# A change to a kernel

A Trainium2 kernel in raw Bass. Each change is traced through the code before it is run; then its result is given, and at the end why.

## The inputs

From the reference program:

~~~python
kernel_name = 'mk_flamingo_gated_d1_seqx_r4_2591c2'
~~~

The reference program's inputs, by name, type and shape:

~~~text
x: float32 [16, 256, 256]
ctx_1024: float32 [16, 256, 256]
g_xattn: float32 [1]
g_ffn: float32 [1]
L0_xattn_Wq: float32 [256, 256]
L0_xattn_bq: float32 [256]
L0_xattn_Wk: float32 [256, 256]
L0_xattn_bk: float32 [256]
L0_xattn_Wv: float32 [256, 256]
L0_xattn_bv: float32 [256]
L0_xattn_Wo: float32 [256, 256]
L0_xattn_bo: float32 [256]
L0_ffn_Wr: float32 [256, 8]
L0_ffn_br: float32 [8]
L0_ffn_W1: float32 [8, 256, 1024]
L0_ffn_b1: float32 [8, 1024]
L0_ffn_W2: float32 [8, 1024, 256]
L0_ffn_b2: float32 [8, 256]
~~~

## The kernel

This version passes the check below. Parts that the changes do not touch are left out, as marked.

~~~python
from contextlib import ExitStack
import concourse.bass as bass
from concourse import mybir
ALU = mybir.AluOpType
ACT = mybir.ActivationFunctionType
AX = mybir.AxisListType
F32 = mybir.dt.float32
F16 = mybir.dt.float16
BF16 = mybir.dt.bfloat16
I32 = mybir.dt.int32
ds = bass.ds
P = 128
EPS = 1e-5
WSCALE = 256.0
HSCALE = 16.0
Q_TERM = [0, 0, 1, 1, 0, 2]
K_TERM = [0, 1, 0, 1, 2, 0]
NTERM = len(Q_TERM)
def flamingo(nc, x, ctx_in, g_xattn, g_ffn, Wq, bq, Wk, bk, Wv, bv, Wo, bo, Wr, br, W1, b1, W2, b2, out):
    NB, L, D = x.shape
    E, _, H = W1.shape
    NH, DH = 16, D // 16
    C = L // P
    M = D // P
    HC = H // P
    T = NB * L
    NI = T // P
    SUB = 2
    TS = SUB * P
    NT = (2 * T + E * (TS - 1)) // TS
    NS = NT * SUB
# ... lines 32 to 36 left out
    with ctx:
        def sem(name):
            return ctx.enter_context(nc.semaphore(name))
# ... lines 40 to 42 left out
        def sb(name, shape, dt, at=None):
            size = 1
            for s in shape[1:]:
                size *= s
            size *= 2 if dt in (F16, BF16) else 4
            size = -(-size // 32) * 32
            where = cursor if at is None else at
            t = nc.alloc_sbuf_tensor_at(name, shape, dt, offset=where[0])
            where[0] += size
            return t
# ... lines 53 to 56 left out
        ident = sb("ident", [P, P], F32)
# ... lines 58 to 61 left out
        gate1 = sb("gate1", [P, NI], F32)
        gate2 = sb("gate2", [P, NI], F32)
        tanh_x = sb("tanh_x", [P, 1], F32)
        tanh_f = sb("tanh_f", [P, 1], F32)
        slot_token = sb("slot_token", [P, NS], I32)
        slot_dest = sb("slot_dest", [P, NS], I32)
        tile_expert = sb("tile_expert", [1, NT], I32)
        W_KEPT = 6
        wall_at = cursor[0]
        wall = sb("wall", [P, E, 2, 2, M * H], F16)
        over = [cursor[0] - (E - W_KEPT) * 2 * 2 * M * H * 2]
        late = [cursor[0]]
        A = over
# ... lines 75 to 86 left out
        wq = sb("wq", [P, M, D], F32, A)
        wk = sb("wk", [P, M, D], F32, A)
        wv = sb("wv", [P, M, D], F32, A)
        assert A[0] >= late[0]
        wo = sb("wo", [P, M, D], F32, A)
        wr = sb("wr", [P, M, E], F32, A)
        out_bias = sb("out_bias", [P, D], F32, A)
        bo_b = sb("bo_b", [P, D], F32, A)
# ... lines 95 to 105 left out
        negmax = sb("negmax", [P, C, NH], F32, A)
# ... lines 107 to 109 left out
        cn = sb("cn", [P, C, D], F32, A)
        cT = sb("cT", [P, M, L], F32, A)
        xres = sb("xres", [P, C, D], F32, A)
        x1b = sb("x1b", [P, C, D], F32, A)
        xn2b = sb("xn2b", [P, C, D], F32, A)
        wst_at = A[0]
        wst = [sb(f"wst{i}", [P, M * H // 2], F32, A) for i in range(2)]
        assert A[0] <= nc.sbuf_usable_end, (A[0], nc.sbuf_usable_end)
        R = late
        b2_b = sb("b2_b", [P, E, D], F32, R)
        x1_all = sb("x1_all", [P, NI, D], F32, R)
        B0 = [R[0]]
        iota_e = sb("iota_e", [P, E], F32, B0)
        iota_b = sb("iota_b", [P, P], F32, B0)
        iota_h = sb("iota_h", [P, P], F16, B0)
        unused_row = sb("unused_row", [P, NS], F32, B0)
        tok_val = sb("tok_val", [P, NI], F32, B0)
        tok_neg = sb("tok_neg", [P, NI], F32, B0)
        t3 = sb("t3", [P, NI, E], F32, B0)
        oh1 = sb("oh1", [P, NI, E], F32, B0)
        oh2 = sb("oh2", [P, NI, E], F32, B0)
        picked = sb("picked", [P, NI, E], BF16, B0)
        masked = sb("masked", [P, NI, E], F32, B0)
        totals = sb("totals", [P, E, NI], F32, B0)
        before = sb("before", [P, E, NI], F32, B0)
        onesf = sb("onesf", [P, E * NI], F32, B0)
        best1 = sb("best1", [P, NI], F32, B0)
        best2 = sb("best2", [P, NI], F32, B0)
        index = sb("index", [P, NI], F32, B0)
        gexp = sb("gexp", [P, NI], F32, B0)
        e_end = sb("e_end", [P, E + 1], F32, B0)
        e_cnt = sb("e_cnt", [P, E], F32, B0)
        e_int = sb("e_int", [P, E], I32, B0)
        e_tiles = sb("e_tiles", [P, E], F32, B0)
        t_end = sb("t_end", [P, E + 1], F32, B0)
        e_off = sb("e_off", [P, E], F32, B0)
        slot = sb("slot", [P, 2, NI], F32, B0)
        slot_i = sb("slot_i", [P, 2, NI], I32, B0)
        slot_t = sb("slot_t", [P, 2, NI], I32, B0)
        slot_col = sb("slot_col", [P, 2, NI], F32, B0)
        slot_row = sb("slot_row", [P, 2, NI], F32, B0)
        NHOT = 16
        hot_row = sb("hot_row", [P, NHOT, P], F16, B0)
        hot_col = sb("hot_col", [P, NHOT, NS], F16, B0)
        tval = sb("tval", [P, 2, NS], F32, B0)
        tsum = sb("tsum", [P, NS], F32, B0)
# ... lines 156 to 173 stand in the diff
        y2b = [sb(f"y2b{i}", [P, DT, D], F32, D0) for i in range(NI // DT)]
        assert D0[0] <= over_at, D0[0]
        banks = ctx.enter_context(nc.psum_tensor("banks", [P, 8, 512], F32))
        def bank(i):
            return banks[:, i, :]
# ... lines 179 to 206 left out
        av_mm, av_evac = sem("av_mm"), sem("av_evac")
        tok_done, cn_ready = sem("tok_done"), sem("cn_ready")
        cT_done, cT_evac, o_done = sem("cT_done"), sem("cT_evac"), sem("o_done")
        xb_ready, x1_ready, xn2_ready = sem("xb_ready"), sem("x1_ready"), sem("xn2_ready")
        x1_stored, xn2_stored = sem("x1_stored"), sem("xn2_stored")
# ... lines 212 to 223 stand in the diff
        picked_ready, rank_done = sem("picked_ready"), sem("rank_done")
        hot_ready, hot_used, lists_ready = sem("hot_ready"), sem("hot_used"), sem("lists_ready")
        idx_ready, dest_ready = sem("idx_ready"), sem("dest_ready")
        xg_full = [sem(f"xg_full{i}") for i in range(2)]
        gT_done, xh_ready, xl_ready = sem("gT_done"), sem("xh_ready"), sem("xl_ready")
# ... lines 229 to 236 left out
        def hold(eng, s, v):
            eng.wait_ge(s, v)
            if not isinstance(v, int):
                eng.sem_inc(passed, 1)
        def wait(eng, s, v):
            if isinstance(v, int) and v <= 0:
                return
            hold(eng, s, v) if eng.engine in HOLDS else eng.wait_ge(s, v)
# ... lines 245 to 252 left out
        assert NB // 2 - 2 == W_KEPT
        def tiles(eng, step, extra, chain=None, per_step=0):
            laps = (NT - 1) // 2 - 1
# ... lines 256 to 264 left out
            for j in range(2 * laps, NT + extra):
                step(j, j // 2, j % 2)
        def there(j, ahead=0):
            return not isinstance(j, int) or 0 <= j + ahead < NT
        def weight_at(e, w, part, a, b):
            return wall[:, ds(e, 1), w, part, a:b].rearrange("p e n -> p (e n)")
        LATE = [(e, w, half) for e in range(W_KEPT, E) for w in range(2) for half in range(2)]
        HALF = M * H // 2
        def weight_rows(e, w, half):
            if w == 0:
                return W1[e, half * P:(half + 1) * P, :]
            return W2[e, half * H // 2:(half + 1) * H // 2, :].rearrange("(c p) n -> p c n", p=P)
        def stage_view(buf, w):
            return buf[:, :] if w == 0 else buf[:, :].rearrange("p (c n) -> p c n", n=D)
        block = ctx.enter_context(nc.Block())
        @block.sync
        def _(sp):
# ... lines 282 to 286 left out
            def store_part(n, par, name):
                src, cut_, stored, full = (kparts, k_split, k_stored, ks_full) if name == "k" else (qparts, q_split, q_stored, qs_full)
                wait(sp, full, 16 * NTERM * (n - 1))
                hold(sp, cut_, n + 1)
                sp.dma_start(part_d[name][par].rearrange("s (m p) t -> p s m t", p=P), src[:]).then_inc(stored, 16)
            def load_part(n, par, name):
                terms, stored, dst, full = (K_TERM, k_stored, ks, ks_full) if name == "k" else (Q_TERM, q_stored, qs, qs_full)
# ... lines 294 to 311 left out
            for dst, w in ((wq, Wq), (wk, Wk), (wv, Wv), (wo, Wo), (wr, Wr)):
                sp.dma_start(dst[:], w.rearrange("(m p) n -> p m n", p=P)).then_inc(consts, 16)
            for i, b in enumerate((bq, bk, bv)):
                sp.dma_start(oT[E * HC + i * M:E * HC + (i + 1) * M, 0, 0:P], b.rearrange("(m p) -> m p", p=P)).then_inc(consts, 16)
            sp.dma_start(bo_b[:], bo.partition_broadcast(P)).then_inc(consts, 16)
            sp.dma_start(br_b[:], br.partition_broadcast(P)).then_inc(consts, 16)
            sp.dma_start(oT[0:E * HC, 0, 0:P], b1.rearrange("e (c p) -> (e c) p", p=P)).then_inc(consts, 16)
# ... lines 319 to 322 left out
            def body(t, par, weights, ahead):
# ... lines 324 to 330 left out
                if weights:
                    for w in range(2):
                        e = t - 1
                        wait(sp, w_lo[w], 2 * (t - 1) + par)
# ... lines 335 to 338 left out
                        sp.dma_start(stage_view(wst[w], w), src).then_inc(w_full[w], 16)
# ... lines 340 to 356 left out
            for i, (e, w, half) in enumerate(LATE):
# ... lines 358 to 360 left out
                if i == 1:
                    results(NB - 1)
                    hold(sp, lg_evac, NB)
                    hold(sp, x1_stored, 16 * NB)
                    hold(sp, xn2_stored, 16 * NB)
                    sp.dma_start(b2_b[:].rearrange("p e d -> p (e d)"), b2.rearrange("e d -> (e d)").partition_broadcast(P)).then_inc(b2_full, 16)
                if i >= 2:
                    hold(sp, late_lo, i - 1)
                sp.dma_start(stage_view(wst[i % 2], w), weight_rows(e, w, half)).then_inc(late_full[i % 2], 16)
            sp.dma_start(x1_all[:], x1_d.rearrange("(i p) d -> p i d", p=P)).then_inc(x1_full, 16)
            hold(sp, y_sent[0], 16 * SUB * ((NT + 1) // 2))
            hold(sp, y_sent[1], 16 * SUB * (NT // 2))
# ... lines 373 to 375 left out
            hold(sp, out_sent, 16 * (NI // DT))
        @block.gpsimd
        def _(pool):
            chain = [0, 0]
            def link(ins):
                chain[0] += 1
                ins.then_inc(pool_chain, 1)
                hold(pool, pool_chain, chain[0] + chain[1])
# ... lines 384 to 386 left out
            nc.gpsimd.memset(ident[:], 0.0)
# ... lines 388 to 390 left out
            hold(pool, pool_const, 1)
            for i in range(2):
                nc.gpsimd.memset(vaug[i][:, :, :, DH:DH + 1], 1.0)
            nc.gpsimd.affine_select(out=ident[:], in_=ident[:], compare_op=ALU.not_equal, fill=1.0, base=0,
# ... lines 395 to 397 left out
            def cut(src, dst):
                link(nc.gpsimd.tensor_tensor(rest[:], src[:], dst[:, 0], ALU.subtract))
                link(nc.gpsimd.tensor_copy(dst[:, 1], rest[:]))
                return nc.gpsimd.tensor_tensor(dst[:, 2], rest[:], dst[:, 1], ALU.subtract)
            def inverse_root(n, which):
                hold(pool, var_ready[which], n + 1)
                nc.gpsimd.tensor_tensor(rstd[which][:], var_eps[which][:], minus_half[:], ALU.pow).then_inc(rstd_ready[which], 1)
            def cut_k(n):
                hold(pool, k_evac, n + 1)
                wait(pool, q_split, n)
                cut(yk, kparts).then_inc(k_split, 1)
            def cut_q(n):
                hold(pool, q_evac, n + 1)
                hold(pool, k_split, n + 1)
                cut(yq, qparts).then_inc(q_split, 1)
            def residual(n):
                hold(pool, xres_full, 16 * (n + 1))
                if isinstance(n, int) and n == 0:
                    hold(pool, obias_ready, 1)
                nc.gpsimd.tensor_tensor(xres[:], xres[:], out_bias[:].unsqueeze(1).broadcast_to([P, C, D]),
                                        ALU.add).then_inc(xb_ready, 1)
            hold(pool, pool_ready, 1)
            inverse_root(0, 0)
            inverse_root(1, 0)
            cut_k(0)
            cut_q(0)
            def body(t, par, weights, ahead):
                n = 2 * t + par
                post = not isinstance(n, int) or n > 0
                if ahead:
                    cut_k(n + 1)
                if post:
# ... lines 430 to 436 stand in the diff
            PER_BODY = 4
            body(0, 0, False, 2)
            body(0, 1, False, 2)
            with pool.Fori(1, NB // 2 - 1) as t:
                chain[1] = (t - 1) * (2 * PER_BODY)
# ... lines 442 to 444 left out
                assert chain[0] == was + 2 * PER_BODY
# ... lines 446 to 449 left out
            inverse_root(NB - 1, 1)
            hold(pool, lg_evac, NB)
            hold(pool, x1_stored, 16 * NB)
            hold(pool, xn2_stored, 16 * NB)
            nc.gpsimd.iota(iota_e[:], [[1, E]], base=-E, channel_multiplier=0, allow_small_or_imprecise_dtypes=True)
            nc.gpsimd.iota(iota_b[:], [[1, P]], base=0, channel_multiplier=0, allow_small_or_imprecise_dtypes=True)
            nc.gpsimd.iota(iota_h[:], [[1, P]], base=0, channel_multiplier=0, allow_small_or_imprecise_dtypes=True)
            nc.gpsimd.iota(unused_row[:], [[P, NS]], base=2 * T - T // 2, channel_multiplier=1, allow_small_or_imprecise_dtypes=True)
# ... lines 458 to 464 stand in the diff
                hold(pool, idx_ready, j + 1)
                wait(pool, gT_done, j - 1)
                for s in range(SUB):
                    nc.gpsimd.indirect_dma_start(xg[par][:, s, :], None, xn2_d,
                                                 bass.IndirectOffsetOnAxis(gather_idx[par][:, s:s + 1], 0)).then_inc(xg_full[par], 16)
            def destinations(j, lap, par):
                wait(pool, y_sent[par], 16 * SUB * lap)
                nc.gpsimd.tensor_copy(dest_idx[par][:], slot_dest[:, ds(j * SUB, SUB)]).then_inc(dest_ready, 1)
                hold(pool, dest_ready, j + 1)
            def scatter(j, par, s):
                hold(pool, y_ready, SUB * j + s + 1)
                nc.gpsimd.indirect_dma_start(y_d, bass.IndirectOffsetOnAxis(dest_idx[par][:, s:s + 1], 0),
# ... lines 477 to 482 stand in the diff
                if there(j, -2):
                    scatter(j - 2, i, 1)
                if there(j, -1):
                    destinations(j - 1, t + (i - 1) // 2, 1 - i)
# ... lines 487 to 489 left out
        def _(act):
            act.dma_start(tanh_x[:], g_xattn.partition_broadcast(P)).then_inc(tanh_ready, 16)
            act.dma_start(tanh_f[:], g_ffn.partition_broadcast(P)).then_inc(tanh_ready, 16)
            act.wait_ge(tanh_ready, 32)
            nc.scalar.activation(tanh_x[:], tanh_x[:], ACT.Tanh).then_inc(tanh_ready, 1)
            nc.scalar.activation(tanh_f[:], tanh_f[:], ACT.Tanh).then_inc(tanh_ready, 1)
            act.wait_ge(b1t_done, 1)
            nc.scalar.activation(bias_col[:].rearrange("p i m -> p (i m)"), banks[:, 7, E * HC:E * HC + 3 * M], ACT.Copy).then_inc(biases_ready, 1)
            nc.scalar.activation(b1_col[:], banks[:, 7, 0:E * HC], ACT.Copy, scale=HSCALE).then_inc(biases_ready, 1)
            act.wait_ge(biases_ready, 1)
            act.wait_ge(pool_ready, 1)
            for m in range(M):
                ins = nc.scalar.activation(probs[0][:, m, 0:P], ident[:], ACT.Identity, bias=bias_col[:, 2, m:m + 1], scale=0.0)
            ins.then_inc(bvcol_ready, 1)
            def norm_T(n):
                act.wait_ge(xT_done, n + 1)
                wait(act, q_done, n)
                nc.scalar.activation(xnT[:].rearrange("p m t -> p (m t)"), bank(1), ACT.Copy).then_inc(xT_evac, 1)
            def context_T(n):
                act.wait_ge(ctxT_done, n + 1)
                wait(act, v_done, n)
                nc.scalar.activation(ctxT[:].rearrange("p m t -> p (m t)"), bank(0), ACT.Copy).then_inc(ctxT_evac, 1)
            def biased(n, which, src, done, split, stored, dst, parts_, evac):
# ... lines 513 to 515 left out
                for m in range(M):
                    nc.scalar.activation(dst[:, m, :], banks[:, src, m * L:(m + 1) * L], ACT.Identity,
                                         bias=bias_col[:, which, m:m + 1])
                for m in range(M):
                    ins = nc.scalar.activation(parts_[:, 0, m, :], banks[:, src, m * L:(m + 1) * L], ACT.Identity,
                                               bias=bias_col[:, which, m:m + 1])
                ins.then_inc(evac, 1)
            def values(n, par):
                act.wait_ge(v_done, n + 1)
                wait(act, av_mm, 8 * (n - 1))
                for c in range(C):
                    ins = nc.scalar.activation(vaug[par][:, c, :, 0:DH], banks[:, 2, c * D:(c + 1) * D].rearrange("p (h d) -> p h d", d=DH), ACT.Copy)
# ... lines 528 to 532 left out
            def attended_T(n):
                act.wait_ge(cT_done, n + 1)
                wait(act, lg_done, n)
                nc.scalar.activation(cT[:].rearrange("p m t -> p (m t)"), bank(3), ACT.Copy).then_inc(cT_evac, 1)
            def norm2_T(n):
                act.wait_ge(x2T_done, n + 1)
                act.wait_ge(o_done, n + 1)
                nc.scalar.activation(cT[:].rearrange("p m t -> p (m t)"), bank(0), ACT.Copy).then_inc(x2T_evac, 1)
# ... lines 541 to 544 left out
            norm_T(1)
            def body(t, par, weights, ahead):
                n = 2 * t + par
                post = not isinstance(n, int) or n > 0
                def high(w):
# ... lines 550 to 555 stand in the diff
                    attended_T(n - 1)
                if weights:
                    high(0)
                    high(1)
                for v in range(8):
                    act.wait_ge(st_done, 8 * n + v + 1)
                    wait(act, av_mm, 8 * n + v - 1)
                    nc.scalar.activation(probs[v % 2][:].rearrange("p h t -> p (h t)"),
                                         banks[:, 2 + 2 * (v % 2):4 + 2 * (v % 2), :].rearrange("p b t -> p (b t)"),
                                         ACT.Exp, scale=float(DH) ** -0.5).then_inc(exp_done, 1)
                    if ahead == 2 and v == 1:
                        context_T(n + 2)
                    if ahead == 2 and v == 4:
                        norm_T(n + 2)
                    if post and v == 5:
                        norm2_T(n - 1)
            bodies(act, body)
            def late_high(i):
                e, w, half = LATE[i]
# ... lines 575 to 580 stand in the diff
            for i in range(1, 2):
                late_high(i)
            act.wait_ge(diff_ready, 1)
            nc.scalar.activation(gexp[:], gexp[:], ACT.Exp).then_inc(gexp_ready, 1)
            for i in range(2, len(LATE)):
                late_high(i)
            act.wait_ge(lists_ready, 3)
            def high_x(j, par):
                act.wait_ge(gT_done, j + 1)
                wait(act, h_done, 4 * (j - 1))
                nc.scalar.activation(xh[par][:].rearrange("p m t -> p (m t)"), bank(4 + par), ACT.Copy,
                                     scale=WSCALE).then_inc(xh_ready, 1)
            def relu(j, e, b):
                half = b // 2
                if b % 2 == 0:
                    wait(act, hl_ready, 2 * (j - 1) + half + 1)
                act.wait_ge(h_done, 4 * j + b + 1)
                for c in (2 * b, 2 * b + 1):
                    ins = nc.scalar.activation(hid[half][:, c % (HC // 2), :], banks[:, b, c % 2 * TS:(c % 2 + 1) * TS],
                                               ACT.Relu, bias=b1_col[:, ds(e * HC + c, 1)], scale=HSCALE / WSCALE / WSCALE)
                ins.then_inc(hid_ready, 1)
            def step(j, t, i):
                if there(j, 1):
                    e = act.value_load(tile_expert[0:1, ds(j + 1, 1)], min_val=0, max_val=E - 1)
# ... lines 605 to 613 left out
            e = act.value_load(tile_expert[0:1, 0:1], min_val=0, max_val=E - 1)
# ... lines 615 to 621 left out
        def _(dve):
            chain = [0, 0]
            def link(ins):
                chain[0] += 1
                ins.then_inc(dve_chain, 1)
                dve.wait_ge(dve_chain, chain[0] + chain[1])
# ... lines 628 to 630 left out
            link(nc.vector.tensor_tensor(out_bias[:], banks[:, 6, 0:D], bo_b[:], ALU.add))
            nc.vector.tensor_scalar(out_bias[:], out_bias[:], tanh_x[:], None, ALU.mult).then_inc(obias_ready, 1)
            def variance(src, which):
# ... lines 634 to 637 left out
                hold(dve, dve_chain, chain[0] + chain[1])
# ... lines 639 to 641 left out
                nc.vector.tensor_scalar(var_eps[which][:], mean_var[which][:, :, 1], EPS, None, ALU.add).then_inc(var_ready[which], 1)
            def normalize(n, src, dst, which, ready):
                dve.wait_ge(rstd_ready[which], n + 1)
                for c in range(C):
                    nc.vector.tensor_scalar(dst[:, c, :], src[:, c, :], mean_var[which][:, c, 0:1], rstd[which][:, c:c + 1],
                                            ALU.subtract, ALU.mult).then_inc(ready, 1)
# ... lines 648 to 653 left out
            def attended(n, c):
                dve.wait_ge(tok_done, 2 * n + c + 1)
                rows = bank(4 + c).rearrange("p (h w) -> p h w", w=32)
                link(nc.vector.reciprocal(recip[c][:].unsqueeze(2), rows[:, :, DH:DH + 1]))
                if c == 0:
                    wait(dve, cT_done, n)
                nc.vector.tensor_tensor(cn[:, c, :].rearrange("p (h d) -> p h d", d=DH), rows[:, :, 0:DH],
                                        recip[c][:].unsqueeze(2).broadcast_to([P, NH, DH]), ALU.mult).then_inc(cn_ready, 1)
            def residual(n):
# ... lines 663 to 665 left out
                for c in range(C):
                    nc.vector.scalar_tensor_tensor(out=x1b[:, c, :], in0=banks[:, 4, c * D:(c + 1) * D], scalar=tanh_x[:],
                                                   in1=xres[:, c, :], op0=ALU.mult, op1=ALU.add).then_inc(x1_ready, 1)
# ... lines 669 to 675 left out
            def router(n):
                dve.wait_ge(lg_done, n + 1)
                nc.vector.tensor_tensor(logits[:, ds(n * C, C), :], banks[:, 1, 0:C * E].rearrange("p (c e) -> p c e", e=E),
                                        br_b[:].unsqueeze(1).broadcast_to([P, C, E]), ALU.add).then_inc(lg_evac, 1)
            def reduce(n, u):
                hp, c = u // 2, u % 2
                dve.wait_ge(mx_done, 16 * n + u + 1)
                if u % 8 == 0:
                    wait(dve, nm_done, 2 * n - 1 + u // 8)
                nc.vector.tensor_reduce(negmax[:, c, 2 * hp:2 * hp + 2], bank(u % 2).rearrange("p (h k) -> p h k", k=L),
                                        AX.X, ALU.max, negate=True).then_inc(mx_red, 1)
            def max_row(n, s):
# ... lines 688 to 705 stand in the diff
                        attended(n - 1, u - 5)
                    if u == 10:
                        max_row(n, 0)
                    if post and u == 13:
                        residual(n - 1)
                max_row(n, 1)
                if ahead == 2:
# ... lines 713 to 715 left out
                for g in range(4):
                    dve.wait_ge(av_mm, 8 * n + 2 * g + 2)
                    if g == 0:
                        wait(dve, tok_done, 2 * n)
                    nc.vector.tensor_copy(oT[:, g, :], banks[:, 6 + g % 2, 0:L]).then_inc(av_evac, 1)
                    if ahead == 2 and g == 0:
# ... lines 722 to 729 stand in the diff
            body(0, 0, False, 2)
            body(0, 1, False, 2)
            with dve.Fori(1, NB // 2 - 1) as t:
                chain[1] = (t - 1) * (2 * PER_BODY)
                was = chain[0]
                body(t, 0, True, 2)
                body(t, 1, True, 2)
                assert chain[0] == was + 2 * PER_BODY, (chain, was)
# ... lines 738 to 742 left out
            residual(NB - 1)
            norm2_stats(NB - 1)
            norm2(NB - 1)
            router(NB - 1)
            dve.wait_ge(iota_ready, 1)
# ... lines 748 to 758 stand in the diff
            def choose(values, best, onehot):
                link(nc.vector.tensor_reduce(best[:], values[:], AX.X, ALU.max))
                link(nc.vector.tensor_tensor(t3[:], values[:], over_e(best[:]), ALU.is_equal))
                link(nc.vector.tensor_tensor(t3[:], t3[:], iota_ie, ALU.mult))
                link(nc.vector.tensor_reduce(index[:], t3[:], AX.X, ALU.min))
                link(nc.vector.tensor_tensor(onehot[:], iota_ie, over_e(index[:]), ALU.is_equal))
            choose(logits, best1, oh1)
            link(nc.vector.scalar_tensor_tensor(out=masked[:], in0=oh1[:], scalar=-BIG, in1=logits[:], op0=ALU.mult, op1=ALU.add))
            choose(masked, best2, oh2)
            nc.vector.tensor_tensor(picked[:], oh1[:], oh2[:], ALU.add).then_inc(picked_ready, 1)
            nc.vector.tensor_tensor(gexp[:], best2[:], best1[:], ALU.subtract).then_inc(diff_ready, 1)
# ... lines 770 to 773 left out
            link(nc.vector.tensor_tensor_scan(bef, onesf[:], tot, 0.0, ALU.mult, ALU.add))
            link(nc.vector.memset(e_end[:, 0:1], 0.0))
            link(nc.vector.tensor_copy(e_end[:, 1:E + 1], before[:, :, NI - 1]))
            link(nc.vector.tensor_tensor(bef, bef, tot, ALU.subtract))
            link(nc.vector.tensor_tensor(e_cnt[:], e_end[:, 1:E + 1], e_end[:, 0:E], ALU.subtract))
            link(nc.vector.tensor_scalar(e_int[:], e_cnt[:], float(TS - 1), None, ALU.add))
            link(nc.vector.tensor_scalar(e_int[:], e_int[:], TS.bit_length() - 1, None, ALU.arith_shift_right))
            link(nc.vector.tensor_copy(e_tiles[:], e_int[:]))
            link(nc.vector.memset(t_end[:, 0:1], 0.0))
            link(nc.vector.tensor_tensor_scan(t_end[:, 1:E + 1], onesf[:, 0:E], e_tiles[:], 0.0, ALU.mult, ALU.add))
            link(nc.vector.scalar_tensor_tensor(out=e_off[:], in0=t_end[:, 0:E], scalar=float(TS), in1=e_end[:, 0:E],
                                                op0=ALU.mult, op1=ALU.subtract))
            link(nc.vector.tensor_tensor(t3[:], before[:].rearrange("p e i -> p i e"),
                                         e_off[:].unsqueeze(1).broadcast_to([P, NI, E]), ALU.add))
            link(nc.vector.tensor_tensor(t3[:], bank(0)[:, 0:NI * E].rearrange("p (i e) -> p i e", e=E), t3[:], ALU.add))
            for k, oh in enumerate((oh1, oh2)):
                link(nc.vector.tensor_tensor(oh[:], oh[:], t3[:], ALU.mult))
                link(nc.vector.tensor_reduce(slot[:, k, :], oh[:], AX.X, ALU.add))
# ... lines 792 to 796 left out
            link(nc.vector.tensor_scalar(tok_neg[:], tok_val[:], 0.0, None, ALU.is_ge))
            link(nc.vector.tensor_tensor(tok_val[:], tok_val[:], tok_neg[:], ALU.add))
            for n in range(2 * NI):
                k, i = n // NI, n % NI
                if n >= NHOT:
                    dve.wait_ge(hot_used, n - NHOT + 1)
# ... lines 803 to 819 stand in the diff
            link(nc.vector.tensor_scalar(tflag[:], tsum[:], 0.0, None, ALU.is_gt))
# ... lines 821 to 830 stand in the diff
                dve.wait_ge(xh_ready, j + 1)
                nc.vector.scalar_tensor_tensor(out=xl[par][:].rearrange("p m t -> p (m t)"), in0=bank(4 + par), scalar=WSCALE,
                                               in1=xh[par][:].rearrange("p m t -> p (m t)"), op0=ALU.mult,
                                               op1=ALU.subtract).then_inc(xl_ready, 1)
            def cut_hidden(j, par, half):
                dve.wait_ge(hid_ready, 4 * j + 2 * (half + 1))
                if half == 0:
                    wait(dve, y_done, SUB * (j - 1))
                cs = slice(half * (HC // 2), (half + 1) * (HC // 2))
                nc.vector.tensor_copy(hh[par][:, cs, :], hid[half][:]).then_inc(hh_ready, 1)
                dve.wait_ge(hh_ready, 2 * j + half + 1)
                nc.vector.tensor_tensor(hl[par][:, cs, :], hid[half][:], hh[par][:, cs, :], ALU.subtract).then_inc(hl_ready, 1)
            def result(j, lap, par, s, e):
                dve.wait_ge(y_done, SUB * j + s + 1)
                if s == 0:
                    wait(dve, y_sent[par], 16 * SUB * lap)
                link(nc.vector.scalar_tensor_tensor(out=yb[par][:, s, :], in0=banks[:, 6 + s, 0:D], scalar=1.0 / HSCALE / WSCALE,
                                                    in1=b2_b[:, ds(e, 1), :].rearrange("p e d -> p (e d)"), op0=ALU.mult, op1=ALU.add))
                nc.vector.scalar_tensor_tensor(out=yb[par][:, s, :], in0=banks[:, 6 + s, D:2 * D], scalar=1.0 / HSCALE / WSCALE,
                                               in1=yb[par][:, s, :], op0=ALU.mult, op1=ALU.add).then_inc(y_ready, 1)
            low_x(0, 0)
            low_x(1, 1)
            for half in range(2):
                cut_hidden(0, 0, half)
            def step(j, t, i):
                if there(j, -1):
                    e = dve.value_load(tile_expert[0:1, ds(j - 1, 1)], min_val=0, max_val=E - 1)
# ... lines 858 to 862 left out
                if there(j, 1):
                    for half in range(2):
                        cut_hidden(j + 1, 1 - i, half)
            tiles(dve, step, 1, chain, SUB)
            dve.wait_ge(x1_full, 16)
            for i in range(NI // DT):
                dve.wait_ge(y_back[i], 32)
                for k in range(DT):
                    n = i * DT + k
                    ins = nc.vector.scalar_tensor_tensor(out=y1b[i][:, k, :], in0=y1b[i][:, k, :], scalar=gate1[:, n:n + 1],
                                                         in1=x1_all[:, n, :], op0=ALU.mult, op1=ALU.add)
                link(ins)
                for k in range(DT):
                    n = i * DT + k
                    ins = nc.vector.scalar_tensor_tensor(out=y1b[i][:, k, :], in0=y2b[i][:, k, :], scalar=gate2[:, n:n + 1],
                                                         in1=y1b[i][:, k, :], op0=ALU.mult, op1=ALU.add)
                ins.then_inc(out_ready, 1)
        @block.tensor
        def _(pe):
            pe.wait_ge(pool_ready, 1)
            pe.wait_ge(consts, 16 * N_CONST)
            NV = E * HC + 3 * M
            nc.tensor.transpose(banks[:, 7, 0:NV], oT[0:NV, 0, 0:P], ident[0:NV, 0:NV]).then_inc(b1t_done, 1)
            pe.wait_ge(bvcol_ready, 1)
            for m in range(M):
                ins = nc.tensor.matmul(banks[:, 6, 0:D], probs[0][:, m, 0:P], wo[:, m, :], start=(m == 0), stop=(m == M - 1))
            ins.then_inc(bvwo_done, 1)
            def turn(src, dst_bank, done):
                for c in range(C):
                    for m in range(M):
                        ins = nc.tensor.transpose(banks[:, dst_bank, m * L + c * P:m * L + (c + 1) * P], src[:, c, m * P:(m + 1) * P], ident[:])
# ... lines 894 to 904 left out
            def project_T(w, src, dst_bank, m):
                for k in range(M):
                    ins = nc.tensor.matmul(banks[:, dst_bank, m * L:(m + 1) * L], w[:, k, m * P:(m + 1) * P], src[:, k, :],
# ... lines 908 to 931 left out
            def v(n, c):
                if c == 0:
                    wait(pe, exp_done, 8 * (n - 2) + 7)
                for m in range(M):
                    ins = nc.tensor.matmul(banks[:, 2, c * D:(c + 1) * D], ctxT[:, m, c * P:(c + 1) * P], wv[:, m, :],
# ... lines 937 to 939 left out
            def scores_max(n, par, u):
# ... lines 941 to 955 left out
                for i in range(2):
                    h = 2 * hp + i
                    ins = nc.tensor.matmul(banks[:, u % 2, i * L:(i + 1) * L], qs[par][0:KR, h, c * P:(c + 1) * P], ks[par][0:KR, h, :],
                                           start=True, stop=True)
                ins.then_inc(mx_done, 1)
            def turn_max(n, s, nxt):
                pe.wait_ge(mx_red, 16 * n + 8 * (s + 1))
                if s == 0:
                    if nxt:
                        pe.wait_ge(k_evac, n + 2)
                    else:
                        pe.wait_ge(av_evac, 4 * n)
# ... lines 968 to 974 stand in the diff
                if v_ in (0, 4):
                    pe.wait_ge(row_full[v_ // 4], 16 * (n + 1))
                if v_ == 0 and nxt:
                    pe.wait_ge(v_evac, n + 2)
# ... lines 979 to 984 left out
                for j in range(4):
                    h = 4 * g + j
                    ins = nc.tensor.matmul(banks[:, 2 + 2 * (v_ % 2) + j // 2, (j % 2) * L:(j % 2 + 1) * L],
                                           ks[par][0:KR + 1, h, c * P:(c + 1) * P], qs[par][0:KR + 1, h, :], start=True, stop=True)
                ins.then_inc(st_done, 1)
            def attend(n, par, v_, nxt):
# ... lines 991 to 1000 left out
                for j in range(4):
                    ins = nc.tensor.matmul(banks[32 * j:32 * j + 32, 6 + g % 2, 0:L], vaug[par][:, c, 4 * g + j, :],
                                           probs[v_ % 2][:, j, :], start=(c == 0), stop=(c == C - 1))
                ins.then_inc(av_mm, 1)
            def turn_out(n, c):
                pe.wait_ge(av_evac, 4 * (n + 1))
                pe.wait_ge(exp_done, 8 * (n + 1))
                for g in range(4):
                    ins = nc.tensor.transpose(banks[:, 4 + c, g * P:(g + 1) * P], oT[:, g, c * P:(c + 1) * P], ident[:])
# ... lines 1010 to 1013 left out
            def output(n, c):
                if c == 0:
                    pe.wait_ge(cT_evac, n + 1)
                for m in range(M):
                    ins = nc.tensor.matmul(banks[:, 4, c * D:(c + 1) * D], cT[:, m, c * P:(c + 1) * P], wo[:, m, :],
# ... lines 1019 to 1021 left out
            def norm2_T(n, ahead):
                pe.wait_ge(xn2_ready, 2 * (n + 1))
                if ahead == 2:
                    pe.wait_ge(ctxT_evac, n + 4)
                turn(xn2b, 0, x2T_done)
            def router(n, ahead):
                pe.wait_ge(x2T_evac, n + 1)
                if ahead == 2:
                    pe.wait_ge(xT_evac, n + 4)
                for c in range(C):
                    for m in range(M):
                        ins = nc.tensor.matmul(banks[:, 1, c * E:(c + 1) * E], cT[:, m, c * P:(c + 1) * P], wr[:, m, :],
# ... lines 1034 to 1045 left out
            def body(t, par, weights, ahead):
                n = 2 * t + par
                post = not isinstance(n, int) or n > 0
                for u in range(16):
                    scores_max(n, par, u)
                    if ahead:
                        if u < 2:
                            k(n + 1, u)
                        elif u < 4:
                            q(n + 1, u - 2)
                        elif u in (6, 7):
                            v(n + 1, u - 6)
                    if post:
                        if u in (4, 5):
                            turn_out(n - 1, u - 4)
                        elif u == 8:
                            attended_T(n - 1)
                        elif u in (11, 12):
                            output(n - 1, u - 11)
                    if u == 9:
                        turn_max(n, 0, ahead > 0)
                    if u in (13, 15):
                        scores(n, par, (u - 13) // 2, ahead > 0, post)
                turn_max(n, 1, ahead > 0)
                for v_ in range(8):
                    if v_ >= 2:
                        scores(n, par, v_, ahead > 0, post)
                    if v_ >= 1:
                        attend(n, par, v_ - 1, ahead > 0)
                    if ahead == 2 and v_ == 1:
                        context_T(n + 2, t + 1, par)
                    if ahead == 2 and v_ == 4:
                        norm_T(n + 2)
                    if post and v_ == 5:
                        norm2_T(n - 1, ahead)
                    if post and v_ == 7:
                        router(n - 1, ahead)
                attend(n, par, 7, ahead > 0)
# ... lines 1084 to 1092 left out
            flat = picked[:].rearrange("p i e -> p (i e)")
            nc.tensor.matmul(banks[:, 0, 0:NI * E], tri[:], flat, start=True, stop=True)
            nc.tensor.matmul(banks[:, 1, 0:NI * E], ones[:], flat, start=True, stop=True).then_inc(rank_done, 1)
            for n in range(2 * NI):
                kk, i = n // NI, n % NI
# ... lines 1098 to 1105 stand in the diff
                for s in range(SUB):
                    for m in range(M):
                        ins = nc.tensor.transpose(banks[:, 4 + par, m * TS + s * P:m * TS + (s + 1) * P], xg[par][:, s, m * P:(m + 1) * P], ident[:])
                ins.then_inc(gT_done, 1)
            def first(j, par, e, c):
# ... lines 1111 to 1114 left out
                dst = banks[:, c // 2, c % 2 * TS:(c % 2 + 1) * TS]
                for m in range(M):
                    a = m * H + c * P
                    hi, lo = weight_at(e, 0, 0, a, a + P), weight_at(e, 0, 1, a, a + P)
                    nc.tensor.matmul(dst, hi, xh[par][:, m, :], start=(m == 0), stop=False)
                    nc.tensor.matmul(dst, hi, xl[par][:, m, :], start=False, stop=False)
                    ins = nc.tensor.matmul(dst, lo, xh[par][:, m, :], start=False, stop=(m == M - 1))
                if c % 2 == 1:
                    ins.then_inc(h_done, 1)
            def second(j, par, e, s, c):
                if c == 0:
                    pe.wait_ge(hl_ready, 2 * (j + 1))
                    wait(pe, y_ready, SUB * (j - 1) + s + 1)
                both = wall[:, ds(e, 1), 1, 0:2, c * D:(c + 1) * D].rearrange("p e s n -> p (e s) n")
                mm = [(banks[:, 6 + s, 0:2 * D], hh[par], both), (banks[:, 6 + s, 0:D], hl[par], both[:, 0, :])]
                for k, (dst, h_, w_) in enumerate(mm if c == 0 else mm[::-1]):
                    ins = nc.tensor.matmul(dst, h_[:, c, s * P:(s + 1) * P], w_, start=(c == 0 and k == 0), stop=(c == HC - 1 and k == 1))
                if c == HC - 1:
# ... lines 1133 to 1138 stand in the diff
            def step(j, t, i):
                if there(j, 1):
                    e1 = pe.value_load(tile_expert[0:1, ds(j + 1, 1)], min_val=0, max_val=E - 1)
                if there(j, -1):
                    e2 = pe.value_load(tile_expert[0:1, ds(j - 1, 1)], min_val=0, max_val=E - 1)
                for c in range(HC):
                    if there(j, 1):
                        first(j + 1, 1 - i, e1, c)
                    if there(j, -1):
                        for k in range(SUB):
                            n = SUB * c + k
                            second(j - 1, 1 - i, e2, n // HC, n % HC)
                    if there(j, 2) and c == HC // 2:
# ... lines 1152 to 1169 left out
~~~

## The check

Each version is built for the chip and then run in the instruction-level simulator with its race detector on. The run must end, and the outputs must be finite and agree with the reference within bounds. A version can fail by a data race, a semaphore race, a deadlock, NaN or inf, wrong values, a read of memory that it has not written, or a refusal by the build. The simulator fills memory that was never written with NaN and refuses most reads of bytes that still belong to an earlier tile.

## Change 1, to the kernel above

~~~diff
--- before.py
+++ after.py
@@ -156,18 +156,22 @@
         tflag = sb("tflag", [P, NS], F32, B0)
         tfull = sb("tfull", [P, NS], F32, B0)
         te3 = sb("te3", [1, NT, E], F32, B0)
+        te_sum = sb("te_sum", [1, NT], F32, B0)
         assert B0[0] <= wst_at, (B0[0], wst_at)
+        G0 = [B0[0]]
+        gather_idx = [sb(f"gather_idx{i}", [P, SUB], I32, G0) for i in range(2)]
+        xg = [sb(f"xg{i}", [P, SUB, D], F32, G0) for i in range(2)]
+        assert G0[0] <= wst_at
         C0 = [R[0]]
-        gather_idx = [sb(f"gather_idx{i}", [P, SUB], I32, C0) for i in range(2)]
         dest_idx = [sb(f"dest_idx{i}", [P, SUB], I32, C0) for i in range(2)]
-        xg = [sb(f"xg{i}", [P, SUB, D], F32, C0) for i in range(2)]
         xh = [sb(f"xh{i}", [P, M, TS], F16, C0) for i in range(2)]
         xl = [sb(f"xl{i}", [P, M, TS], F16, C0) for i in range(2)]
         hid = [sb(f"hid{i}", [P, HC // 2, TS], F32, C0) for i in range(2)]
-        hh = [sb(f"hh{i}", [P, HC, TS], F16, C0) for i in range(2)]
-        hl = [sb(f"hl{i}", [P, HC, TS], F16, C0) for i in range(2)]
         yb = [sb(f"yb{i}", [P, SUB, D], F32, C0) for i in range(2)]
-        assert C0[0] <= nc.sbuf_usable_end, C0[0]
+        hh = [sb("hh0", [P, HC, TS], F16, C0), sb("hh1", [P, HC, TS], F16, G0)]
+        assert C0[0] <= B0[0]
+        hl = [sb(f"hl{i}", [P, HC, TS], F16, G0) for i in range(2)]
+        assert G0[0] <= nc.sbuf_usable_end, G0[0]
         D0 = [wall_at]
         DT = 4
         y1b = [sb(f"y1b{i}", [P, DT, D], F32, D0) for i in range(NI // DT)]
@@ -212,12 +216,12 @@
         x2T_done, x2T_evac = sem("x2T_done"), sem("x2T_evac")
         lg_done, lg_evac = sem("lg_done"), sem("lg_evac")
         w_full = [sem(f"w_full{i}") for i in range(2)]
-        w_hi = sem("w_hi")
+        w_hi, w_scaled = sem("w_hi"), sem("w_scaled")
         w_lo = [sem(f"w_lo{i}") for i in range(2)]
         dve_chain = sem("dve_chain")
         pool_chain = sem("pool_chain")
         late_full = [sem(f"late_full{i}") for i in range(2)]
-        late_hi, late_lo = sem("late_hi"), sem("late_lo")
+        late_hi, late_scaled, late_lo = sem("late_hi"), sem("late_scaled"), sem("late_lo")
         b2_full, x1_full = sem("b2_full"), sem("x1_full")
         iota_ready = sem("iota_ready")
         diff_ready, gexp_ready = sem("diff_ready"), sem("gexp_ready")
@@ -430,7 +434,14 @@
                     residual(n - 1)
                 if ahead:
                     cut_q(n + 1)
-                if ahead == 2:
+                if weights:
+                    for w in range(2):
+                        hold(pool, w_scaled, 2 * (2 * (t - 1) + par) + w + 1)
+                        nc.gpsimd.tensor_tensor(weight_at(t - 1, w, 1, par * HALF, (par + 1) * HALF), wst[w][:],
+                                                weight_at(t - 1, w, 0, par * HALF, (par + 1) * HALF), ALU.subtract).then_inc(w_lo[w], 1)
+                        if w == 0 and ahead == 2:
+                            inverse_root(n + 2, 0)
+                elif ahead == 2:
                     inverse_root(n + 2, 0)
                 if post:
                     inverse_root(n - 1, 1)
@@ -458,7 +469,11 @@
             nc.gpsimd.memset(onesf[:], 1.0)
             nc.gpsimd.iota(tok_val[:], [[P, NI]], base=-T // 2, channel_multiplier=1,
                            allow_small_or_imprecise_dtypes=True).then_inc(iota_ready, 1)
-            hold(pool, lists_ready, 3)
+            for i, (e, w, half) in enumerate(LATE):
+                hold(pool, late_scaled, i + 1)
+                nc.gpsimd.tensor_tensor(wall[:, e, w, 1, half * HALF:(half + 1) * HALF], wst[i % 2][:],
+                                        wall[:, e, w, 0, half * HALF:(half + 1) * HALF], ALU.subtract).then_inc(late_lo, 1)
+            hold(pool, lists_ready, 1)
             def gather(j, lap, par):
                 wait(pool, xg_full[par], 16 * SUB * lap)
                 nc.gpsimd.tensor_copy(gather_idx[par][:], slot_token[:, ds(j * SUB, SUB)]).then_inc(idx_ready, 1)
@@ -477,6 +492,7 @@
                                              yb[par][:, s, :], None).then_inc(y_sent[par], 16)
             gather(0, 0, 0)
             gather(1, 0, 1)
+            hold(pool, lists_ready, 3)
             def step(j, t, i):
                 if there(j, 2):
                     gather(j + 2, t + 1, i)
@@ -550,6 +566,8 @@
                     act.wait_ge(w_full[w], 16 * (2 * (t - 1) + par + 1))
                     nc.scalar.activation(weight_at(t - 1, w, 0, par * HALF, (par + 1) * HALF), wst[w][:], ACT.Copy,
                                          scale=WSCALE).then_inc(w_hi, 1)
+                    act.wait_ge(w_hi, 2 * (2 * (t - 1) + par) + w + 1)
+                    nc.scalar.activation(wst[w][:], wst[w][:], ACT.Copy, scale=WSCALE).then_inc(w_scaled, 1)
                 if ahead:
                     prep(n + 1, 1 - par)
                 if post:
@@ -575,6 +593,8 @@
                 act.wait_ge(late_full[i % 2], 16 * (i // 2 + 1))
                 nc.scalar.activation(wall[:, e, w, 0, half * HALF:(half + 1) * HALF], wst[i % 2][:], ACT.Copy,
                                      scale=WSCALE).then_inc(late_hi, 1)
+                act.wait_ge(late_hi, i + 1)
+                nc.scalar.activation(wst[i % 2][:], wst[i % 2][:], ACT.Copy, scale=WSCALE).then_inc(late_scaled, 1)
             late_high(0)
             attended_T(NB - 1)
             norm2_T(NB - 1)
@@ -688,18 +708,12 @@
                 dve.wait_ge(nm_done, 2 * n + s + 1)
                 wait(dve, row_full[s], 16 * n)
                 nc.vector.tensor_copy(negmax_row[s][:], banks[0:8, 7, 0:L]).then_inc(nm_evac, 1)
-            def low(dst, stage, hi):
-                return nc.vector.scalar_tensor_tensor(out=dst, in0=stage[:], scalar=WSCALE, in1=hi, op0=ALU.mult, op1=ALU.subtract)
             for n in range(2):
                 norm1_stats(n, 0, n)
                 norm1(n, n)
             def body(t, par, weights, ahead):
                 n = 2 * t + par
                 post = not isinstance(n, int) or n > 0
-                def weight_low(w):
-                    dve.wait_ge(w_hi, 2 * (2 * (t - 1) + par) + w + 1)
-                    low(weight_at(t - 1, w, 1, par * HALF, (par + 1) * HALF), wst[w],
-                        weight_at(t - 1, w, 0, par * HALF, (par + 1) * HALF)).then_inc(w_lo[w], 1)
                 for u in range(16):
                     reduce(n, u)
                     if post and u in (5, 6):
@@ -722,8 +736,6 @@
                         norm1(n + 2, par)
                     if post and g == 0:
                         norm2(n - 1)
-                    if weights and g in (1, 2):
-                        weight_low(g - 1)
                     if post and g == 3:
                         router(n - 1)
             PER_BODY = 2 + 2 + 2
@@ -748,11 +760,6 @@
             dve.wait_ge(lg_evac, NB)
             dve.wait_ge(xn2_stored, 16 * NB)
             dve.wait_ge(x1_stored, 16 * NB)
-            def late_low(i):
-                e, w, half = LATE[i]
-                dve.wait_ge(late_hi, i + 1)
-                low(wall[:, e, w, 1, half * HALF:(half + 1) * HALF], wst[i % 2],
-                    wall[:, e, w, 0, half * HALF:(half + 1) * HALF]).then_inc(late_lo, 1)
             def over_e(a):
                 return a.unsqueeze(2).broadcast_to([P, NI, E])
             iota_ie = iota_e[:].unsqueeze(1).broadcast_to([P, NI, E])
@@ -803,17 +810,6 @@
                 nc.vector.tensor_scalar(hot_row[:, n % NHOT, :], iota_h[:], slot_row[:, k, i:i + 1], None, ALU.is_equal)
                 nc.vector.tensor_scalar(hot_col[:, n % NHOT, :], iota_h[:, 0:NS], slot_col[:, k, i:i + 1], tok_val[:, i:i + 1],
                                         ALU.is_equal, ALU.mult).then_inc(hot_ready, 1)
-                if n % 8 == 7:
-                    late_low(n // 8)
-            dve.wait_ge(gexp_ready, 1)
-            link(nc.vector.tensor_scalar(index[:], gexp[:], 1.0, None, ALU.add))
-            link(nc.vector.reciprocal(index[:], index[:]))
-            link(nc.vector.tensor_scalar(gate1[:], index[:], tanh_f[:], None, ALU.mult))
-            link(nc.vector.tensor_tensor(gate2[:], gate1[:], gexp[:], ALU.mult))
-            link(nc.vector.tensor_tensor(te3[:], iota_b[0:1, 0:NT].unsqueeze(2).broadcast_to([1, NT, E]),
-                                         t_end[0:1, 1:E + 1].unsqueeze(1).broadcast_to([1, NT, E]), ALU.is_ge))
-            link(nc.vector.tensor_reduce(tsum[0:1, 0:NT], te3[:], AX.X, ALU.add))
-            nc.vector.tensor_scalar(tile_expert[:], tsum[0:1, 0:NT], float(E - 1), None, ALU.min).then_inc(lists_ready, 1)
             dve.wait_ge(hot_used, 2 * NI)
             link(nc.vector.tensor_copy(tval[:], banks[:, 2, 0:2 * NS].rearrange("p (k j) -> p k j", k=2)))
             link(nc.vector.tensor_tensor(tsum[:], tval[:, 0, :], tval[:, 1, :], ALU.add))
@@ -821,10 +817,19 @@
             link(nc.vector.tensor_tensor(tfull[:], tsum[:], tflag[:], ALU.subtract))
             link(nc.vector.tensor_scalar(tfull[:], tfull[:], float(T // 2), None, ALU.add))
             nc.vector.tensor_copy(slot_token[:], tfull[:]).then_inc(lists_ready, 1)
+            link(nc.vector.tensor_tensor(te3[:], iota_b[0:1, 0:NT].unsqueeze(2).broadcast_to([1, NT, E]),
+                                         t_end[0:1, 1:E + 1].unsqueeze(1).broadcast_to([1, NT, E]), ALU.is_ge))
+            link(nc.vector.tensor_reduce(te_sum[:], te3[:], AX.X, ALU.add))
+            nc.vector.tensor_scalar(tile_expert[:], te_sum[:], float(E - 1), None, ALU.min).then_inc(lists_ready, 1)
             link(nc.vector.tensor_scalar(tflag[:], tval[:, 1, :], 0.0, float(T), ALU.not_equal, ALU.mult))
             link(nc.vector.tensor_tensor(tfull[:], tfull[:], tflag[:], ALU.add))
             link(nc.vector.scalar_tensor_tensor(out=tflag[:], in0=tsum[:], scalar=0.0, in1=unused_row[:], op0=ALU.is_equal, op1=ALU.mult))
             nc.vector.tensor_tensor(slot_dest[:], tfull[:], tflag[:], ALU.add).then_inc(lists_ready, 1)
+            dve.wait_ge(gexp_ready, 1)
+            link(nc.vector.tensor_scalar(index[:], gexp[:], 1.0, None, ALU.add))
+            link(nc.vector.reciprocal(index[:], index[:]))
+            link(nc.vector.tensor_scalar(gate1[:], index[:], tanh_f[:], None, ALU.mult))
+            link(nc.vector.tensor_tensor(gate2[:], gate1[:], gexp[:], ALU.mult))
             dve.wait_ge(lists_ready, 3)
             dve.wait_ge(b2_full, 16)
             def low_x(j, par):
@@ -968,7 +973,7 @@
                 else:
                     pe.wait_ge(nm_evac, 2 * n + 1)
                 for c in range(C):
-                    ins = nc.tensor.matmul(banks[0:8, 7, c * P:(c + 1) * P], negmax[:, c, 8 * s:8 * s + 8], ident[:], start=True, stop=True)
+                    ins = nc.tensor.transpose(banks[0:8, 7, c * P:(c + 1) * P], negmax[:, c, 8 * s:8 * s + 8], ident[:])
                 ins.then_inc(nm_done, 1)
             def scores(n, par, v_, nxt, post):
                 g, c = v_ // 2, v_ % 2
@@ -1098,8 +1103,6 @@
                 pe.wait_ge(hot_ready, n + 1)
                 nc.tensor.matmul(banks[:, 2, kk * NS:(kk + 1) * NS], hot_row[:, n % NHOT, :], hot_col[:, n % NHOT, :],
                                  start=(i == 0), stop=(i == NI - 1)).then_inc(hot_used, 1)
-            pe.wait_ge(lists_ready, 3)
-            pe.wait_ge(late_lo, len(LATE))
             def gathered_T(j, lap, par):
                 pe.wait_ge(xg_full[par], 16 * SUB * (lap + 1))
                 wait(pe, xl_ready, j - 1)
@@ -1133,6 +1136,8 @@
                     ins.then_inc(y_done, 1)
             gathered_T(0, 0, 0)
             gathered_T(1, 0, 1)
+            pe.wait_ge(lists_ready, 2)
+            pe.wait_ge(late_lo, len(LATE))
             e = pe.value_load(tile_expert[0:1, 0:1], min_val=0, max_val=E - 1)
             for c in range(HC):
                 first(0, 0, e, c)
~~~

### Trace

1. The hunks in order.
 - Allocation: adds `te_sum`; moves `gather_idx` and `xg` to a new cursor G0 that starts at `B0[0]`; moves `hh1` and both `hl` behind them; keeps `dest_idx`, `xh`, `xl`, `hid`, `yb`, `hh0` in C0.
 - Semaphores: adds `w_scaled` and `late_scaled`.
 - Pool body: adds the low-half subtraction, with `inverse_root(n + 2, 0)` between the two.
 - Pool tail: adds eight late subtractions, then `hold(pool, lists_ready, 1)`; a later hold of 3 follows the first gathers.
 - ACT: rescales `wst` in place, in the body and late.
 - DVE: drops `low`, `weight_low` and `late_low`; reorders token list, expert list, destinations, gates.
 - PE: `turn_max` becomes a transpose into bank 7; the waits on `lists_ready` and `late_lo` move behind two `gathered_T` calls.

2. Shapes. `NB // 2 - 2 == 6` gives NB=16. L=256, D=256, M=C=2 follow from one-bank uses. The old `n % 8 == 7` over 64 trips served eight LATE entries, so E=8. Four hidden banks of two chunks give HC=8, H=1024. T=4096, NI=32, TS=256, NT=10232//256=39, NS=78.

3. B0 in bytes from R. Through `onesf` it is 9056; `best1` ends at 9184, `best2` at 9312, `index` at 9440, `gexp` at 9568. The small arrays and slot arrays reach 11104, `hot_row` 15200, `hot_col` 17696, `tval` 18336, `tsum` 18656, `tflag` 18976, `tfull` 19296, `te3` 20544, `te_sum` 20704.
 C0: `dest_idx` to 64, `xh` to 2112, `xl` to 4160, `hid` to 12352, `yb` to 16448, `hh0` to 20544. The new `assert C0[0] <= B0[0]` is 20544 <= 20704 and holds.
 G0: indices to 20768, `xg` to 24864, `hh1` to 28960, `hl` to 37152. The old C0 ended at 36992, so growth is 160 bytes. Lines 53-56, 58-61, 75-86, 95-105 and 107-109 are left out, so neither `wst_at` nor the end total can be formed.

4. Do the gates race with ACT? They now follow the third `lists_ready`, and ACT starts `high_x` after `act.wait_ge(lists_ready, 3)`. `xh0` covers 64-1088 and `xh1` 1088-2112: `iota_b`, `iota_h`, `unused_row`, `tok_val`, `tok_neg`, part of `t3`. In B0 the gates touch only `index` and `gexp` at 9312-9568. The last reader of `unused_row` is a linked op before the third increment. So `xh` misses them.
 `hid1` covers 8256-12352 and does hit them. `relu` waits on `h_done`, which needs `first(0, ...)` to read `xl[0]`; `low_x(0, 0)` sits on the DVE after the linked `gate2`. The wait inside `first` is in lines left out, but its code is untouched and it consumes `xl`. The overlap is ordered provided that wait is there.

5. Can the early gather overwrite something live? `xg` lies beyond B0 and below `wst_at`, on phase-one buffers such as `xres` and `x1b`. Pool has passed `lg_evac` NB, `x1_stored` and `xn2_stored`. The last reads of `cT` and `xn2b` by PE lead to `lg_done` and then `lg_evac`; DMA reads of `x1b` and `xn2b` end with the stored counts. `xn2_d` is complete by the same hold. The gather needs only `slot_token`, written in full at the first increment, so the weaker hold of 1 suffices.

6. `lists_ready` counts: 1 is `slot_token`, 2 is `tile_expert`, 3 is `slot_dest`, all from the DVE in order. PE needs `tile_expert` and waits for 2. Pool waits for 3 before any `destinations`, which also overwrites `iota_e` and `iota_b` at 0-64. `te_sum` has its own bytes, so `tsum` survives for `tflag`. `tfull` is rewritten several linked ops after `slot_token` reads it.

7. Body weights, trip t=1, par=0. SP loads `wst[0]`; ACT writes the high half, `w_hi` 1; `act.wait_ge(w_hi, 1)` precedes the in-place scaling, so that write does not overtake the read. `w_scaled` 1 releases Pool, which writes the low half and raises `w_lo[0]`. For w=1 the values are 2 and 2. At t=1, par=1 they are 3 and 4; at t=6, par=1: 2*11+1=23 and 24. SP reloads on `w_lo[w]` 2*(t-1)+par, which now implies that Pool's read, and ACT's write before it, are finished.

8. Can Pool stall the loop? Before `inverse_root(n - 1, 1)` it waits for `high(1)` of body n. ACT issues `high(1)` before the first Exp of body n. DVE consumes the statistics' roots only at g=0, after `av_mm`, hence after an Exp. ACT and SP reached `high(1)` in the older order without norm2 of n-1, since that norm came after those Exps. `inverse_root(n + 2, 0)` needs the variance, computed before g=0. No cycle closes.

9. Late weights. i=0: `late_full[0]` 16, high, `late_hi` 1, scale, `late_scaled` 1, Pool, `late_lo` 1. i=2: SP held `late_lo` 1 before refilling `wst[0]`. i=7 needs `late_lo` 6. ACT's entries from 2 wait on `diff_ready`, which the DVE gives after `iota_ready`; Pool raises that before its late loop. Pool's writes of experts 6 and 7 land on phase-one bytes, after `lg_evac` NB. PE waits for `late_lo` 8 before `first`, and `hh1` and `hl`, possibly over `wst`, are written only after `h_done`.

10. Operands. `wst` is [P,1024] F32, `weight_at` [P,1024] F16, both SBUF, so legal for GpSimd. Scaling by 256 is exact and the subtraction is the one the DVE did. The Trainium skill's GPSIMD reference warns that consecutive Pool instructions are no barrier between cores; these operands stay in their own partitions and depend on no Pool predecessor.

11. The transpose takes `negmax` [128,8] with a 128x128 identity and gives [8,128], F32 to F32, the geometry of the old matmul. The PSUM page says a `first_mm` clears bits, not data, so column halves c=0 and c=1 survive. No `attend` group is open in bank 7 at u=9 or just before the v loop.

12. Early `gathered_T(0)` and `(1)` write banks 4 and 5. The DVE's read of bank 2 into `tval` precedes `lists_ready` 1; banks 0 to 3 are rewritten only after the wait for 2. Bank 4's last DVE readers precede `lg_evac`.

13. Weighing. The riskiest new access is the gates' use of `index` and `gexp` after the third `lists_ready`, under `hid1`; it is closed by `low_x(0, 0)` standing behind the linked `gate2`. What stays open is the space assertions, whose totals cannot be formed. The forecast is a pass.

Verdict before the run: it passes the check (chance of passing: 85 in 100).

### Result

The version passed the check.

## Why change 1 passed

A near version failed with a data race:

~~~text
RaceCondition: Single-core race (core 0)
WRITE(xg0_155) without proper synchronization with prior op READ(iota_b_115) which is DVE instruction #863, but this WRITE is only synchronized with DVE instructions through #862. The current op is SDMA packets on SWDGE queue 0 (qPoolDynamic) engines 0,1,2,3,4,5,6,7,8,9,10,11,12,13,14,15 (#0 on engine 0).
Prior Instruction I-3344 : DVE TensorTensor out=[dt.float32@te3_149_set:[[312, 1], [1, 312]]] in=[dt.float32@iota_b_115_set:[[128, 1], [1, 39], [0, 8]], dt.float32@t_end_136_set+1:[[9, 1], [0, 39], [1, 8]]] op=AluOpType.is_ge  update:S[dve_chain]++1
[cut]
~~~

From that version to this one:

~~~diff
--- before.py
+++ after.py
@@ -159,15 +159,18 @@
         te_sum = sb("te_sum", [1, NT], F32, B0)
         assert B0[0] <= wst_at, (B0[0], wst_at)
+        G0 = [B0[0]]
+        gather_idx = [sb(f"gather_idx{i}", [P, SUB], I32, G0) for i in range(2)]
+        xg = [sb(f"xg{i}", [P, SUB, D], F32, G0) for i in range(2)]
+        assert G0[0] <= wst_at
         C0 = [R[0]]
-        gather_idx = [sb(f"gather_idx{i}", [P, SUB], I32, C0) for i in range(2)]
         dest_idx = [sb(f"dest_idx{i}", [P, SUB], I32, C0) for i in range(2)]
-        xg = [sb(f"xg{i}", [P, SUB, D], F32, C0) for i in range(2)]
         xh = [sb(f"xh{i}", [P, M, TS], F16, C0) for i in range(2)]
         xl = [sb(f"xl{i}", [P, M, TS], F16, C0) for i in range(2)]
         hid = [sb(f"hid{i}", [P, HC // 2, TS], F32, C0) for i in range(2)]
-        hh = [sb(f"hh{i}", [P, HC, TS], F16, C0) for i in range(2)]
-        hl = [sb(f"hl{i}", [P, HC, TS], F16, C0) for i in range(2)]
         yb = [sb(f"yb{i}", [P, SUB, D], F32, C0) for i in range(2)]
-        assert C0[0] <= nc.sbuf_usable_end, C0[0]
+        hh = [sb("hh0", [P, HC, TS], F16, C0), sb("hh1", [P, HC, TS], F16, G0)]
+        assert C0[0] <= B0[0]
+        hl = [sb(f"hl{i}", [P, HC, TS], F16, G0) for i in range(2)]
+        assert G0[0] <= nc.sbuf_usable_end, G0[0]
         D0 = [wall_at]
         DT = 4
~~~

The place that could break most easily is the early gather. Pool now starts `gather(0, 0, 0)` after `hold(pool, lists_ready, 1)`, which covers the DVE only through the copy into `slot_token`. The DVE then still runs the expert list, whose first operation reads `iota_b[0:1, 0:NT]`, so the gather's target must not share bytes with any B0 buffer still in use.

`G0 = [B0[0]]` ensures this. It puts `gather_idx` and `xg` at 20704 bytes from R, after `te_sum`, the last B0 buffer. The added `assert G0[0] <= wst_at` keeps them clear of the weight staging.

The near version kept both in C0. There `xg0` covers bytes 128 to 2176, and `iota_b` covers 32 to 544. The message names this pair: the write of `xg0_155` by SWDGE against the read of `iota_b_115` in DVE instruction #863 (I-3344, output `te3_149`), with synchronization only through #862.

The deciding rule comes from the code and the message: a wait orders a write only behind what precedes the counted increment. In the passing kernel before the change the same overlap was protected by `hold(pool, lists_ready, 3)`, as the expert list's read of `iota_b` came before all three increments. Buffers still in C0 need no such move: `destinations` comes after the later hold of 3, and ACT waits for 3 before `high_x`. The hold of 3 does not cover `hid1`, which lies over the gates' `index` and `gexp`; it rests on the `h_done` chain of step 4.

On a chip. No chip run of this version is shown, and a pass in the simulator leaves that open.

The trace in hindsight. The forecast was right. Step 5 decided it: "`xg` lies beyond B0" and "the weaker hold of 1 suffices"; step 3 supplies the bytes, which recount to 20704 and 24864. It never names the `iota_b` read, and step 13 ranks the gates' `index` and `gexp` as riskier. Step 4 relied on the left-out wait in `first`, step 8 on a left-out variance call, and step 5 on guessed occupants under `xg`. The pass settles the space assertions left open in step 3. The message's 39, 8 and 9 confirm NT, E and the width of `t_end`.

To carry over. When a consumer's wait is lowered to an earlier count of a shared semaphore, list every operation that now follows that increment, and check that the consumer's destination shares no bytes with what they read or write.
